# A change to a kernel

A Trainium2 kernel in raw Bass for eight cores. Each change is traced through the code before it is run; then its result is given, and at the end why.

## The inputs

From the reference program:

~~~python
kernel_name = 'mk_seq_postln_d1_jaxref_4096_dffe32'
def setup_inputs(seed: int = 0):
    np.random.seed(seed)
    _w = jnp.asarray
    def _L0_attn_setup():
        import jax, jax.numpy as jnp
        import numpy as np
        EMB_DIM = 4096
        N_HEADS = 32
        QKV_DIM = EMB_DIM // N_HEADS
        B, S = (4, 4096)
        key = jax.random.key(seed)
        ks = jax.random.split(key, 7)
        std = 1.0 / np.sqrt(EMB_DIM)
        x = jax.random.normal(ks[0], (B, S, EMB_DIM), dtype=jnp.float32)
        Wq = jax.random.normal(ks[1], (EMB_DIM, QKV_DIM, N_HEADS), dtype=jnp.float32) * std
        bq = jnp.zeros((QKV_DIM, N_HEADS), dtype=jnp.float32)
        Wk = jax.random.normal(ks[2], (EMB_DIM, QKV_DIM, 1), dtype=jnp.float32) * std
        bk = jnp.zeros((QKV_DIM, 1), dtype=jnp.float32)
        Wv = jax.random.normal(ks[3], (EMB_DIM, QKV_DIM, 1), dtype=jnp.float32) * std
        bv = jnp.zeros((QKV_DIM, 1), dtype=jnp.float32)
        return {'x': x, 'Wq': Wq, 'bq': bq, 'Wk': Wk, 'bk': bk, 'Wv': Wv, 'bv': bv}
    _L0_attn_in = _L0_attn_setup()
    def _L0_ffn_setup():
        import jax, jax.numpy as jnp
        import numpy as np
        SCALING = 32.0 / 16.0
        key = jax.random.key(seed)
        ks = jax.random.split(key, 7)
        B, T, D, O, R, E = (4, 2048, 4096, 4096, 16, 8)
        x = jax.random.normal(ks[0], (B, T, D), dtype=jnp.float32)
        base_W = jax.random.normal(ks[1], (O, D), dtype=jnp.float32) * D ** (-0.5)
        base_b = jax.random.normal(ks[2], (O,), dtype=jnp.float32) * 0.01
        router_W = jax.random.normal(ks[3], (2 * E - 1, D), dtype=jnp.float32) * D ** (-0.5)
        router_b = jax.random.normal(ks[4], (2 * E - 1,), dtype=jnp.float32) * 0.01
        A = jax.random.normal(ks[5], (E, R, D), dtype=jnp.float32) * D ** (-0.5)
        Bm = jax.random.normal(ks[6], (E, O, R), dtype=jnp.float32) * R ** (-0.5)
        assigned_idx = 0
        others = [i for i in range(E) if i != assigned_idx]
        expert_map = jnp.array([assigned_idx] * E + others, dtype=jnp.int32)
        return {'x': x, 'base_W': base_W, 'base_b': base_b, 'router_W': router_W, 'router_b': router_b, 'A': A, 'B': Bm, 'expert_map': expert_map}
    _L0_ffn_in = _L0_ffn_setup()
    _d = {
        "L0_attn_x": _L0_attn_in["x"],
        "L0_attn_Wq": _L0_attn_in["Wq"],
        "L0_attn_bq": _L0_attn_in["bq"],
        "L0_attn_Wk": _L0_attn_in["Wk"],
        "L0_attn_bk": _L0_attn_in["bk"],
        "L0_attn_Wv": _L0_attn_in["Wv"],
        "L0_attn_bv": _L0_attn_in["bv"],
        "L0_ffn_base_W": _L0_ffn_in["base_W"],
        "L0_ffn_base_b": _L0_ffn_in["base_b"],
        "L0_ffn_router_W": _L0_ffn_in["router_W"],
        "L0_ffn_router_b": _L0_ffn_in["router_b"],
        "L0_ffn_A": _L0_ffn_in["A"],
        "L0_ffn_B": _L0_ffn_in["B"],
        "L0_ffn_expert_map": _L0_ffn_in["expert_map"],
    }
    _x0 = _d["L0_attn_x"]
    _d["L0_attn_x"] = jax.random.normal(jax.random.fold_in(jax.random.key(seed), 1), (2, 8192, 4096), dtype=_x0.dtype)
    del _x0
    return _d
~~~

## The kernel

This version passes the check below. Parts that the changes do not touch are left out, as marked.

~~~python
from contextlib import ExitStack
import numpy as np
import ml_dtypes
import concourse.bass as bass
import concourse.mybir as mybir
from concourse.bass_utils import run_bass_kernel_spmd
F32 = mybir.dt.float32
BF16 = mybir.dt.bfloat16
I32 = mybir.dt.int32
AF = mybir.ActivationFunctionType
ALU = mybir.AluOpType
AX = mybir.AxisListType
NT = 2048
T = 16
NCH = 32
D = 4096
NHS = 16
HW = 256
SCALE_Q = 1.0 / float(np.sqrt(128.0))
EPS = 1e-5
NQP = 64
QC = 129
KO = NCH * QC
AHEAD = 7
SUMMED = 11
# ... lines 26 to 34 left out
    def inc(self, instr, amount=1):
        instr.then_inc(self.h, amount)
        self.n += amount
        return self.n
# ... lines 39 to 117 left out
SLOT = {h: h % 2 for h in range(14)}
SLOT[14], SLOT[15] = 2, 0
# ... lines 120 to 129 left out
W_TILE = {h: (done_step(FINAL[h - 2]) + 2) // 8 + 1 for h in (9, 10, 11, 12)}
assert max(W_TILE.values()) < T, W_TILE
SUM_AT = {9: W_TILE[9] + 1, 10: W_TILE[10] + 1}
# ... lines 133 to 143 left out
def build_program():
# ... lines 145 to 147 left out
    xt_d = dram("xt", [T, 128, D])
# ... lines 149 to 163 left out
    eye = np.eye(128, dtype=np.float32)
# ... lines 165 to 170 left out
    sel_h = nc.inline_tensor(
        np.ascontiguousarray(np.concatenate([low[:, None], 1.0 - low[:, None], m4], axis=1)), "c_sel")
# ... lines 173 to 175 left out
    with st:
        st.enter_context(nc.allow_low_precision(reason="sums in float32, rounded once as stored"))
        mk = lambda name: Sem(nc, st, name)
# ... lines 179 to 181 left out
        def place(at, *what):
            for name, n, dt in what:
                sz = n * (2 if dt is BF16 else 4)
                mem[name] = nc.alloc_sbuf_tensor_at(name, [128, n], dt, offset=at)
                at += (sz + 31) // 32 * 32
            assert at <= top, (what[-1][0], at, top)
            return at
        at = place(base0, ("xT", T * D, BF16))
        wat = at
        at = place(at, ("w0", NCH * HW, BF16), ("w1", NCH * HW, BF16))
        at = place(at, ("wr", SUMMED * HW, BF16), ("std", T, F32), ("ep2", T, F32),
                   ("p2", 2048, BF16))
        place(at - 4096, ("bqs", 32, F32))
        place(at - 4096, ("bn2", T * 54, F32), ("mv2", 2 * T, F32), ("ln2", T, F32),
              ("rs2", T, F32), ("nmn", T, F32), ("nm2", T, F32))
        regQ = at
        at = place(regQ, ("qk", T * 256, BF16))
        place(regQ, *[(f"wqs{i}", 2048, BF16) for i in range(4)])
        regT = at
        at = place(regT + 8192, ("wqk", NCH * 258, BF16), ("wv", NCH * 128, BF16),
                   ("biasqk", 256, F32))
        regV = at
        at = place(regV, ("vT", NT, BF16))
        place(at, *[(f"za{i}", HW, BF16) for i in range(NZA)])
# ... lines 206 to 212 stand in the diff
                   ("qm0", 128, BF16), ("qm1", 128, BF16), ("nm", 128, BF16),
                   ("nmsw", 128, BF16), ("tq0", 128, BF16), ("tq1", 128, BF16))
        after_attention = b1
# ... lines 216 to 221 stand in the diff
        assert b1 <= regV, (b1, regV)
        place(at, ("sr0", 512, BF16), ("sr1", 256, BF16), ("var1", T, F32), ("lnv", T, F32),
              ("rst", T, F32))
        place(at + 2048, ("idm", 128, BF16), ("idf", 128, F32),
              ("sel", 6, F32), ("sxn", T, F32), ("epsc", 1, F32), ("bvc", 1, F32),
              ("bqc", 1, F32), ("kmx", 1, F32), ("kmn", 1, F32))
        c1 = place(regT, ("btb", D, BF16), ("bb8", D, BF16))
        regC = c1
        c1 = place(regC, ("arw", NCH * 143, BF16))
        c1 = place(c1, ("ars0", 143, F32), ("ars1", 143, F32), ("ars2", 143, F32))
        assert c1 <= after_attention, (c1, after_attention)
        c2 = place(regV, ("rbb", 15, F32), ("iota", 120, BF16), ("emi", 15, I32), ("emf", 15, F32),
# ... lines 234 to 239 left out
        place(regC, ("w2", NCH * HW, BF16))
        f1 = regC + NCH * HW * 2
        place(f1, ("tm0", 512, F32), ("tm1", 512, F32), *[(f"yo{i}", 512, F32) for i in range(3)])
        w2at = regC
        w12n = (w2at - (wat + NCH * HW * 2)) // 2 + NCH * HW
        w12h = nc.alloc_sbuf_tensor_at("w12", [128, w12n], BF16, offset=wat + NCH * HW * 2)
        m = {k: v.ap() for k, v in mem.items()}
        rows = [nc.alloc_sbuf_tensor_at(f"row{t}", [128, D], BF16,
                                        offset=base0 + row_home(t) * D * 2).ap() for t in range(T)]
        y8 = [nc.alloc_sbuf_tensor_at(f"y8_{q}", [128, 512], F32,
                                      offset=base0 + 6 * D * 2 + q * 2048).ap() for q in range(8)]
        pS = [st.enter_context(nc.psum_tensor(f"pS{i}", [128, 1024], F32)).ap() for i in range(2)]
        pN = st.enter_context(nc.psum_tensor("pN", [128, 512], F32)).ap()
# ... lines 253 to 255 left out
        pV = [pN, pM]
        xT = m["xT"].rearrange("p (t c n) -> p t c n", t=T, c=NCH)
        W = [m[f"w{i}"].rearrange("p (c n) -> p c n", c=NCH) for i in range(3)]
# ... lines 259 to 263 left out
        qk = m["qk"].rearrange("p (t n) -> p t n", t=T)
        bn2 = m["bn2"].rearrange("p (t n) -> p t n", t=T)
        vT, WRt, idm, idf = m["vT"], m["wr"], m["idm"], m["idf"]
        QE = [m["qe0"], m["qe1"]]
        PB = [m["p0"], m["p1"], m["p2"]]
        KM = [[m["km00"], m["km01"]], [m["km10"], m["km11"]]]
        QM = [m["qm0"], m["qm1"]]
        low_, high_ = m["sel"][:, 0:1], m["sel"][:, 1:2]
        m4_ = [m["sel"][:, 2 + j:3 + j] for j in range(4)]
        def oT(t):
            return qk[:, t, 0:128]
        def hwT(t):
            return qk[:, t, 128:256]
        def slab(h, lo, hi):
            if h in (13, 14):
                return bass.AP(w12h, (h - 13) * (w12n - NCH * HW) + lo * HW,
                               [[w12n, 128], [HW, hi - lo], [1, HW]])
            return W[SLOT[h]][:, lo:hi, :]
        def w12(c):
            return bass.AP(w12h, c * HW, [[w12n, 128], [w12n - NCH * HW, 2], [1, HW]])
# ... lines 284 to 290 stand in the diff
        s_wr = mk("s_wr")
        s_eye = mk("s_eye")
        s_g = mk("s_g"); s_ge = mk("s_ge"); s_gd = mk("s_gd"); s_ga = mk("s_ga")
        s_bd = mk("s_bd")
        r_z = Ring(nc, st, "s_z", 4)
        r_za = Ring(nc, st, "s_za", NZA)
        s_q = mk("s_q"); s_qe = mk("s_qe"); s_vq = mk("s_vq"); s_ve = mk("s_ve")
# ... lines 298 to 303 stand in the diff
        s_ar = mk("s_ar"); s_bt = mk("s_bt"); s_c3 = mk("s_c3"); s_b8 = mk("s_b8")
        s_nmx = mk("s_nmx"); s_er = mk("s_er"); s_hw = mk("s_hw"); s_ht = mk("s_ht")
        s_hte = mk("s_hte")
        s_u = mk("s_u"); s_vv = mk("s_vv"); s_ue = mk("s_ue"); s_vve = mk("s_vve")
        s_c = mk("s_c"); s_ct = mk("s_ct"); s_ca = mk("s_ca")
        s_row = [[mk(f"s_row{t}_{i}") for i in range(2)] for t in range(6)]
        s_mv = mk("s_mv"); s_l2 = mk("s_l2"); s_r2 = mk("s_r2"); s_n2 = mk("s_n2")
        s_y = mk("s_y"); s_yv = mk("s_yv"); r_y = Ring(nc, st, "s_yd", 3); r_y8 = Ring(nc, st, "s_y8", 8)
        def w_landed(eng, h, j):
            eng.wait_ge(s_w[SLOT[h]][j].h, 16 * (TURN[h] + 1))
# ... lines 314 to 322 left out
        with nc.Block() as blk:
            @blk.gpsimd
            def _(g):
                def load_w(h):
                    s = SLOT[h]
                    if h >= 2 and h != 14:
# ... lines 329 to 347 stand in the diff
                            s_wv.inc(g.dma_start(wv[:, cs, :], wv_d[:, cs, :]), 16)
                for half in range(2):
                    cs = slice(16 * half, 16 * half + 16)
                    at_k = KO + 2048 * half
                    s_kv.inc(g.dma_start(m["wqk"][:, at_k:at_k + 2048],
                                         wk_d[:, cs, :].rearrange("p c n -> p (c n)")), 16)
# ... lines 354 to 365 left out
                def km(a):
                    if a >= 2:
                        g.wait_ge(s_s.h, 8 * (a - 1))
                    k_ = qk[:, a, 128:256]
                    s_km.inc(g.tensor_scalar(out=KM[a % 2][0], in0=k_, scalar1=low_, scalar2=high_,
                                             op0=ALU.mult, op1=ALU.add))
                    s_km.inc(g.tensor_scalar(out=KM[a % 2][1], in0=k_, scalar1=high_, scalar2=low_,
                                             op0=ALU.mult, op1=ALU.add))
# ... lines 374 to 387 left out
                def vm(H):
                    a, hf = H // 2, H % 2
                    if H >= 2:
                        g.wait_ge(s_nd.h, 4 * (H - 1))
                    dst = bass.AP(mem[f"vm{H % 2}"], 0, [[512, 128], [132, 4], [32, 4], [1, 4]])
# ... lines 393 to 398 stand in the diff
                    for h in W_TILE:
# ... lines 400 to 406 stand in the diff
                for half in range(2):
                    cs = slice(16 * half, 16 * half + 16)
                    s_ar.inc(g.dma_start(arw[:, cs, :], ar_d[:, cs, :]), 16)
                s_bt.inc(g.dma_start(m["btb"], bt_d), 16)
                s_b8.inc(g.dma_start(m["bb8"], bb_d.unsqueeze(0).to_broadcast([128, D])), 16)
# ... lines 412 to 416 left out
                for i in range(NJ * T):
# ... lines 418 to 424 left out
                    s_ca.inc(g.tensor_tensor(piece, m[f"tm{i % 2}"], piece, ALU.add))
            @blk.sync
            def _(sy):
                s_idm.inc(sy.dma_start(idm, id_h.ap()), 16)
                def store_z(k):
# ... lines 430 to 432 left out
                    ring.issue(sy, z_d[t * 128:t * 128 + 128, h * HW:h * HW + HW], m[zo])
                for k in range(NA):
                    store_z(k)
                    if k == 0:
                        s_bv.inc(sy.dma_start(m["bvc"], bv_d.unsqueeze(1)), 16)
                    if k == 40:
                        s_id.inc(sy.dma_start(idf, idf_h.ap()), 16)
                        s_id.inc(sy.dma_start(m["sel"], sel_h.ap()), 16)
# ... lines 441 to 496 left out
                    r_y8.landed(sy, i)
            @blk.tensor
            def _(te):
                def mm(k, c):
                    kind, h, t, o = JOBS[k]
# ... lines 502 to 516 stand in the diff
                        if c == 2 * h:
                            te.wait_ge(s_eye.h, h + 1)
                    if kind == "ar":
                        ins = te.matmul(out[:, 0:143], xT[:, t, c, :], arw[:, c, :],
                                        start=(c == 0), stop=(c == NCH - 1))
                        if c == NCH - 1:
                            s_g.inc(ins)
                        return
                    ins = te.matmul(out[:, 0:HW], xT[:, t, c, :], W[SLOT[h]][:, c, :],
# ... lines 526 to 528 left out
                    if kind == "d":
# ... lines 530 to 532 left out
                        ins = te.matmul(out[:, 0:HW], hwT(t), m["btb"][:, h * HW:h * HW + HW],
                                        start=False, stop=True)
                    s_g.inc(ins)
                def values(gq):
                    bank = pN if gq % 2 == 0 else pM
# ... lines 538 to 541 left out
                    for c in range(NCH):
                        ins = te.matmul(bank.rearrange("p (t n) -> p t n", t=4), wv[:, c, :],
                                        xT[:, 4 * gq:4 * gq + 4, c, :],
                                        start=(c == 0), stop=(c == NCH - 1))
                    s_vq.inc(ins)
                for k in range(NA):
# ... lines 548 to 551 left out
                    if k == NA - 12:
# ... lines 553 to 555 left out
                        s_bqp.inc(te.matmul(pN[:, 0:128], m["biasqk"][:, 0:128], idf,
# ... lines 557 to 560 left out
                for t in range(T):
                    if t >= 2:
                        te.wait_ge(s_qe.h, t - 1)
                    for c in range(NCH):
                        ins = te.matmul(pS[t % 2][:, 0:2 * QC].rearrange("p (j n) -> p j n", j=2),
                                        xT[:, t, c, :], wqk(c),
                                        start=(c == 0), stop=(c == NCH - 1))
                    s_q.inc(ins)
                def scores(n):
                    a, hf, s = n // 8, (n // 4) % 2, n % 4
                    if s == 0:
                        te.wait_ge(s_km.h, 2 * a + 2)
                        te.wait_ge(s_qx.h, 2 * a + hf + 1)
# ... lines 574 to 577 left out
                    for g in range(4):
                        r = slice(32 * g, 32 * g + 32)
                        ins = te.matmul(pC[g], KM[a % 2][hf][r, :],
                                        QE[hf][r, s * 512:s * 512 + 512], start=True, stop=True)
                    s_s.inc(ins)
                def reduce_p(n):
                    H, s = n // 4, n % 4
                    te.wait_ge(s_ex.h, 2 * n + 2)
                    if s == 0:
                        te.wait_ge(s_vm.h, H + 1)
                        if H == 0:
# ... lines 589 to 595 stand in the diff
                                        PB[n % 3][:, g * 512:g * 512 + 512],
                                        start=(s == 0), stop=(s == 3))
                    s_nd.inc(ins)
                def turn_e(H):
                    te.wait_ge(s_xt.h, H + 1)
                    if H == 0:
                        te.wait_ge(s_id.h, 32)
                        te.wait_ge(s_ve.h, 4)
                    elif H % 2 == 0:
                        te.wait_ge(s_ot.h, H // 2)
                    elif H >= 3:
                        te.wait_ge(s_vs.h, H // 2)
                    else:
                        te.wait_ge(s_dv.h, 1)
                    s_tr.inc(te.transpose(pM[:, 0:128], m[f"e{H % 2}"], idf))
                def mean_o(a):
                    te.wait_ge(s_dv.h, 2 * a + 2)
                    te.wait_ge(s_sx.h, a + 1)
                    te.matmul(pM[:, 0:128], m["onef"], m[f"ou{a % 2}"], start=True, stop=False)
                    s_mn.inc(te.matmul(pM[:, 0:128], m["sxb"], idf, start=False, stop=True))
# ... lines 616 to 622 left out
                def turn_h(t):
# ... lines 624 to 626 left out
                    else:
                        te.wait_ge(s_vs.h, T)
                    s_ht.inc(te.matmul(pM[:, 0:128], m[f"hb{t % 2}"], idm, start=True, stop=True))
                k, c = NA, 0
                for n in range(NSTEP):
                    a, i = n // 8, n % 8
                    scores(n)
                    if n >= 2 and n % 2 == 0:
                        reduce_p(n - 2)
                        reduce_p(n - 1)
                    for x in range(gemm_mms(n)):
                        mm(k, c)
# ... lines 639 to 651 stand in the diff
                reduce_p(NSTEP - 2)
                reduce_p(NSTEP - 1)
                for k in range(NB, NJOB):
                    kind, h, t, o = JOBS[k]
                    for c in range(NCH):
                        mm(k, c)
                        if k == NB and c == 8:
                            var_x(T - 2, 2 * T - 1)
                        if k == NB and c == 28:
                            turn_e(2 * T - 1)
# ... lines 662 to 670 left out
                def unit_u(t):
# ... lines 672 to 677 left out
                    for c in range(NCH):
                        if t == 0:
                            if c % 8 == 0:
                                w_landed(te, 13, c // 8)
                                w_landed(te, 14, c // 8)
                            if c == 26:
                                te.wait_ge(s_eye.h, 14)
                            if c == 28:
                                te.wait_ge(s_eye.h, 15)
# ... lines 687 to 692 left out
                def unit_v(t):
                    out = pV[t % 2][:, 0:HW]
                    if t == 0:
                        te.wait_ge(s_xt.h, 2 * T)
# ... lines 697 to 700 left out
                    for c in range(NCH):
                        if t == 0:
                            if c % 8 == 0:
                                w_landed(te, 15, c // 8)
                            if c == 30:
                                te.wait_ge(s_eye.h, 16)
                        te.matmul(out, xT[:, t, c, :], W[0][:, c, :], start=(c == 0), stop=False)
                        if t >= 2 and c in SLOTS_V:
                            slot(t, len(SLOTS_U) + SLOTS_V.index(c))
                    s_vv.inc(te.matmul(out, hwT(t), m["btb"][:, 15 * HW:16 * HW],
                                       start=False, stop=True))
                def corr(i):
# ... lines 713 to 721 left out
                    for x0, x1, fix in parts:
                        here = bank[:, x0 * HW:x1 * HW]
                        cols = slice(j * 512 + x0 * HW, j * 512 + x1 * HW)
                        ins = te.matmul(here, hwT(t), m["btb"][:, cols], start=True, stop=not fix)
                        if fix:
                            ins = te.matmul(here, oT(t), WRt[:, cols], start=False, stop=True)
                    s_c.inc(ins)
                def slot(t, q):
# ... lines 730 to 736 stand in the diff
                unit_v(1)
                for t in range(2, T):
                    unit_u(t)
                    unit_v(t)
            @blk.scalar
            def _(sc):
                def evict_z(k):
# ... lines 744 to 756 left out
                    s_ge.inc(sc.activation(zo, pF[k % 2][:, 0:HW], AF.Copy))
                def evict_v(gq):
# ... lines 759 to 761 left out
                    bank = pN if gq % 2 == 0 else pM
# ... lines 763 to 775 left out
                def deviation(a):
                    sc.wait_ge(s_vs.h, a + 1)
# ... lines 778 to 843 left out
            def _(v):
                def put(ins):
                    s_v.inc(ins)
                def own():
                    v.wait_ge(s_v.h, s_v.n)
                def eye(h):
                    w_landed(v, h, (2 * h) // 8)
                    if h == 0:
                        v.wait_ge(s_idm.h, 16)
                    if h in (13, 14):
                        at_ = bass.AP(w12h, (h - 13) * (w12n - NCH * HW) + 2 * h * HW,
                                      [[w12n, 128], [HW + 128, 2], [1, 128]])
                    else:
                        at_ = bass.AP(mem[f"w{SLOT[h]}"], 2 * h * HW,
                                      [[NCH * HW, 128], [HW + 128, 2], [1, 128]])
                    s_eye.inc(v.tensor_tensor(at_, at_, idm.unsqueeze(1).to_broadcast([128, 2, 128]),
                                              ALU.add))
                def sum_w(h, j):
                    if j == 0:
                        v.wait_ge(s_eye.h, h + 1)
                        for q in range(4):
# ... lines 865 to 870 stand in the diff
                eye(1)
                for h in range(2):
                    for j in range(4):
                        sum_w(h, j)
                for i in range(NQP):
                    for h in W_BEFORE:
                        if W_BEFORE[h] == i:
                            eye(h)
                    c, half = i // 2, i % 2
                    r_wq.landed(v, i)
                    src = m[f"wqs{i % 4}"].rearrange("p (d h) -> p d h", h=32)
                    at_q = QC * c + 64 * half
                    s_wqr.inc(v.reduce_sum(m["wqk"][:, at_q:at_q + 64], src, axis=AX.X))
                    if i == 24:
                        v.wait_ge(s_bq.h, 16)
                        put(v.reduce_sum(m["bqc"], m["bqs"], axis=AX.X))
                        own()
                        s_bqr.inc(v.tensor_copy(m["biasqk"][:, 0:128],
                                                m["bqc"].to_broadcast([128, 128])))
                    for h in W_BEFORE:
                        if i - W_BEFORE[h] in (0, 3, 6, 9):
                            sum_w(h, (i - W_BEFORE[h]) // 3)
                swap = [(x + 16) % 32 for x in range(32)]
                def prep(a):
                    q_, k_ = qk[:, a, 0:128], qk[:, a, 128:256]
                    put(v.tensor_reduce(m["kmx"], k_, axis=AX.X, op=ALU.max, negate=True))
                    put(v.tensor_reduce(m["kmn"], k_, axis=AX.X, op=ALU.min, negate=True))
                    own()
                    put(v.tensor_scalar(out=m["t1q"], in0=q_, scalar1=m["kmx"], scalar2=None,
                                        op0=ALU.mult))
                    own()
                    put(v.scalar_tensor_tensor(m["nm"], q_, m["kmn"], m["t1q"], ALU.mult, ALU.min))
                    own()
                    put(v.stream_shuffle(m["nmsw"], m["nm"], swap))
                    own()
                    put(v.tensor_scalar(out=m["tq0"], in0=m["nmsw"], scalar1=high_, scalar2=None,
                                        op0=ALU.mult))
                    put(v.tensor_scalar(out=m["tq1"], in0=m["nmsw"], scalar1=low_, scalar2=None,
                                        op0=ALU.mult))
# ... lines 910 to 917 stand in the diff
                        v.wait_ge(s_s.h, 8 * (a - 1) + 4 * hf + 4)
                    s_qx.inc(v.tensor_tensor(
                        QE[hf].rearrange("p (j d) -> p j d", j=16),
                        QM[hf].unsqueeze(1).to_broadcast([128, 16, 128]),
                        m["dmask" if a else "dmask0"].rearrange("p (j d) -> p j d", j=16),
                        ALU.mult))
                v.wait_ge(s_bqp.h, 1)
                put(v.tensor_copy(m["biasqk"][:, 0:128], pN[:, 0:128]))
                own()
# ... lines 927 to 929 left out
                for t in range(T):
                    v.wait_ge(s_q.h, t + 1)
                    put(v.tensor_scalar(out=m["sxn"][:, t:t + 1], in0=pS[t % 2][:, 128:129],
                                        scalar1=-1.0 / D, scalar2=None, op0=ALU.mult))
                    both = pS[t % 2][:, 0:2 * QC].rearrange("p (j n) -> p j n", j=2)
                    s_qe.inc(v.tensor_tensor(qk[:, t, :].rearrange("p (j n) -> p j n", j=2),
                                             both[:, :, 0:128],
                                             m["biasqk"].rearrange("p (j n) -> p j n", j=2),
                                             ALU.add))
                    if t == 2:
                        eye(7)
                    if t == 10:
                        eye(8)
                    if t in (3, 5, 7, 9):
                        sum_w(7, (t - 3) // 2)
                    if t in (11, 13):
                        sum_w(8, (t - 11) // 2)
                    if t == 12:
                        v.wait_ge(s_qe.h, T - 3)
                        v.wait_ge(s_ve.h, 4)
                        v.wait_ge(s_c2.h, 16)
                        prep(0)
                    if t >= 14:
                        expand(0, t - 14)
                v.wait_ge(s_qe.h, T)
# ... lines 955 to 972 stand in the diff
                    both = pM[:, 0:128].rearrange("p (g c) -> p g c", g=4)
                    rc = m["rc"].rearrange("p (g c) -> p g c", g=4)
                    put(v.reciprocal(rc, both[:, :, 16:32]))
# ... lines 976 to 986 stand in the diff
                def fold(a):
                    v.wait_ge(s_ot.h, a + 1)
                    v.wait_ge(s_g.h, RAWEND[a] + 1)
                    s_fold.inc(v.tensor_tensor(xT[:, a, :, :], xT[:, a, :, :],
                                               oT(a).unsqueeze(1).to_broadcast([128, NCH, 128]),
                                               ALU.add))
                def squares(a):
                    v.wait_ge(s_fold.h, a + 1)
                    if a >= 1:
                        v.wait_ge(s_vs.h, a)
                    sq, half = m["sq"], m["sr0"]
                    for i in range(2):
                        src = xT[:, a, 16 * i:16 * i + 16, :]
                        own()
                        put(v.tensor_tensor(sq.rearrange("p (c n) -> p c n", c=16), src, src,
                                            ALU.mult))
                        own()
                        put(v.tensor_tensor(sq[:, 0:1024], sq[:, 0:1024], sq[:, 1024:2048],
                                            ALU.add))
                        own()
                        if i == 0:
                            put(v.tensor_tensor(half, sq[:, 0:512], sq[:, 512:1024], ALU.add))
                        else:
                            put(v.tensor_tensor(sq[:, 0:512], sq[:, 0:512], sq[:, 512:1024],
                                                ALU.add))
                    own()
                    put(v.tensor_tensor(half, half, sq[:, 0:512], ALU.add))
                    own()
                    if a >= 1:
                        v.wait_ge(s_vr.h, a)
                    s_sq.inc(v.tensor_tensor(m["sr1"], half[:, 0:256], half[:, 256:512], ALU.add))
                    v.wait_ge(s_sq.h, a + 1)
# ... lines 1019 to 1042 stand in the diff
                    div(2 * a)
# ... lines 1044 to 1053 stand in the diff
                    if a == 0:
                        sum_w(8, 2)
                        sum_w(8, 3)
                def gate_a(t):
                    k = next(x for x in BY_AR if JOBS[x][2] == t)
                    v.wait_ge(s_g.h, k + 1)
# ... lines 1060 to 1065 left out
                    put(v.scalar_tensor_tensor(m[f"lg{t % 2}"], ars[:, 128:143],
                                               m["rst"][:, t:t + 1], m["rbb"], ALU.mult, ALU.add))
                    own()
                    s_nmx.inc(v.reduce_max(m[f"nmx{t % 2}"], m[f"lg{t % 2}"], axis=AX.X,
                                           negate=True))
                def gate_b(t):
                    ars, er = m[f"ars{t % 3}"], m[f"er{t % 2}"]
                    v.wait_ge(s_er.h, t + 1)
                    own()
                    if t >= 1:
                        v.wait_ge(s_hw.h, t)
                    put(v.reciprocal(m["rcp"], m[f"sme{t % 2}"]))
                    put(v.max(m["m8"], er))
                    own()
                    put(v.match_replace(m["rest"], m["m8"], er, 0.0))
                    own()
                    put(v.tensor_tensor(m["ps"], er, m["rest"], ALU.subtract))
                    own()
                    put(v.tensor_tensor(m["w8x"].rearrange("p (e n) -> p e n", e=8),
                                        m["oh"].rearrange("p (e n) -> p e n", e=8),
                                        m["ps"].unsqueeze(1).to_broadcast([128, 8, 15]),
                                        ALU.mult))
                    own()
                    put(v.reduce_sum(m["w8"], m["w8x"].rearrange("p (e n) -> p e n", e=8),
                                     axis=AX.X))
# ... lines 1091 to 1097 left out
                def evict_d(k):
# ... lines 1099 to 1105 left out
                    s_gd.inc(v.scalar_tensor_tensor(zo, m["bb8"][:, h * HW:h * HW + HW],
                                                    m["std"][:, t:t + 1], pF[k % 2][:, 0:HW],
                                                    ALU.mult, ALU.add))
# ... lines 1109 to 1117 left out
                put(v.tensor_copy(m["emf"], m["emi"]))
                own()
                put(v.tensor_tensor(m["oh"].rearrange("p (e n) -> p e n", e=8),
                                    m["iota"].rearrange("p (e n) -> p e n", e=8),
                                    m["emf"].unsqueeze(1).to_broadcast([128, 8, 15]),
                                    ALU.is_equal))
                own()
                put(v.tensor_scalar(out=m["oh"], in0=m["oh"], scalar1=2.0, scalar2=None,
                                    op0=ALU.mult))
                held = None
                for k in range(NB, NJOB):
# ... lines 1129 to 1131 left out
                        if held is not None:
                            gate_b(held)
                        held = t
                        if t == T - 1:
                            gate_b(t)
                    elif kind == "d":
# ... lines 1138 to 1143 stand in the diff
                    own()
                    s_mv.inc(v.bn_aggr(m["mv2"][:, 2 * t:2 * t + 2], bn2[:, t, :]))
                    v.wait_ge(s_mv.h, 2 * t + 1)
                    s_mv.inc(v.tensor_scalar(out=m["nmn"][:, t:t + 1], in0=m["mv2"][:, 2 * t:2 * t + 1],
                                             scalar1=-1.0, scalar2=None, op0=ALU.mult))
                def corr_a(i):
# ... lines 1150 to 1153 left out
                    s_ct.inc(v.scalar_tensor_tensor(m[f"tm{i % 2}"], m["bb8"][:, j * 512:j * 512 + 512],
                                                    m["std"][:, t:t + 1], pC[i % 4],
                                                    ALU.mult, ALU.add))
                def corr_b(i):
                    t, j = i // NJ, i % NJ
                    v.wait_ge(s_ca.h, i + 1)
                    put(v.bn_stats(bn2[:, t, 6 * j:6 * j + 6], rows[t][:, j * 512:j * 512 + 512]))
                def end_u(t):
                    v.wait_ge(s_u.h, t + 1)
                    dst = rows[t][:, 13 * HW:15 * HW]
                    s_ue.inc(v.scalar_tensor_tensor(dst, m["bb8"][:, 13 * HW:15 * HW],
                                                    m["std"][:, t:t + 1], pF[t % 2],
                                                    ALU.mult, ALU.add))
                    v.wait_ge(s_ue.h, t + 1)
                    put(v.bn_stats(bn2[:, t, 42:48], dst))
                def end_v(t):
                    v.wait_ge(s_vv.h, t + 1)
                    dst = rows[t][:, 15 * HW:16 * HW]
                    s_vve.inc(v.scalar_tensor_tensor(dst, m["bb8"][:, 15 * HW:16 * HW],
                                                     m["std"][:, t:t + 1], pV[t % 2][:, 0:HW],
                                                     ALU.mult, ALU.add))
                    v.wait_ge(s_vve.h, t + 1)
                    put(v.bn_stats(bn2[:, t, 48:54], dst))
# ... lines 1177 to 1262 left out
~~~

## The check

Each version is built for the chip and then run in the instruction-level simulator with its race detector on. The run must end, and the outputs must be finite and agree with the reference within bounds. A version can fail by a data race, a semaphore race, a deadlock, NaN or inf, wrong values, a read of memory that it has not written, or a refusal by the build. The simulator fills memory that was never written with NaN and refuses most reads of bytes that still belong to an earlier tile.

## Change 1, to the kernel above

~~~diff
--- before.py
+++ after.py
@@ -206,7 +206,8 @@
         at = place(at, *[(f"zo{i}", HW, BF16) for i in range(4)])
         b1 = place(regT, ("qe0", 2048, BF16), ("qe1", 2048, BF16), ("p0", 2048, BF16),
                    ("p1", 2048, BF16), ("dmask", 2048, BF16), ("vm0", 512, BF16),
-                   ("vm1", 512, BF16), ("e0", 128, F32), ("ou0", 128, F32))
+                   ("vm1", 512, BF16), ("e0", 128, F32), ("ou0", 128, F32),
+                   ("t1p", 128, F32))
         wvat = regT + 8192 + NCH * 258 * 2
         assert b1 <= wvat
         b1 = place(wvat, *[(f"km{i}{x}", 128, BF16) for i in range(2) for x in range(2)],
@@ -216,6 +217,7 @@
         place(b1, ("t1q", 128, F32))
         b1 = place(b1, ("e1", 128, F32), ("ou1", 128, F32), ("rc", 64, F32))
         place(b1, ("dmask0", 2048, BF16))
+        place(b1, ("x4", 512, F32))
         b1 = place(b1, ("sq", 2048, BF16))
         assert b1 <= wvat + NCH * 128 * 2
         b1 = place(b1, ("onef", 128, F32), ("oneb", 128, BF16), ("sxb", 128, F32))
@@ -284,7 +286,7 @@
         s_id = mk("s_id"); s_idm = mk("s_idm"); s_bq = mk("s_bq"); s_bqr = mk("s_bqr"); s_bqp = mk("s_bqp")
         s_bqk = mk("s_bqk"); s_bv = mk("s_bv"); s_kv = mk("s_kv"); s_wv = mk("s_wv"); s_one = mk("s_one")
         s_x = [mk(f"s_x{t}") for t in range(T)]
-        s_x0 = [mk(f"s_x0_{j}") for j in range(4)]
+        s_x0 = [mk(f"s_x0_{j}") for j in range(2)]
         s_w = [[mk(f"s_w{i}_{j}") for j in range(4)] for i in range(3)]
         r_wq = Ring(nc, st, "s_wq", 4)
         s_wqr = mk("s_wqr")
@@ -298,6 +300,8 @@
         s_c2 = mk("s_c2"); s_pz = mk("s_pz")
         s_km = mk("s_km"); s_vm = mk("s_vm"); s_qx = mk("s_qx"); s_s = mk("s_s")
         s_ex = mk("s_ex"); s_nd = mk("s_nd"); s_xt = mk("s_xt"); s_tr = mk("s_tr")
+        s_xp = mk("s_xp"); s_kx = mk("s_kx"); s_nm = mk("s_nm"); s_sh = mk("s_sh"); s_qm = mk("s_qm")
+        s_pp = mk("s_pp")
         s_dv = mk("s_dv"); s_mn = mk("s_mn"); s_sx = mk("s_sx"); s_ot = mk("s_ot"); s_fold = mk("s_fold")
         s_sq = mk("s_sq"); s_vr = mk("s_vr"); s_vs = mk("s_vs"); s_lnv = mk("s_lnv")
         s_std = mk("s_std"); s_v = mk("s_v")
@@ -329,19 +333,24 @@
                         before = [x for x in range(h) if SLOT[x] == s][-1]
                         g.wait_ge(s_g.h, FINAL[before] + 1)
                         if before < SUMMED:
-                            g.wait_ge(s_wr.h, 4 * (before + 1))
+                            g.wait_ge(s_wr.h, 8 * (before + 1))
                     for j in range(4):
                         s_w[s][j].inc(g.dma_start(slab(h, 8 * j, 8 * j + 8),
                                                   wt_d[h, :, 8 * j:8 * j + 8, :]), 16)
                 for j in range(4):
-                    s_x0[j].inc(g.dma_start(xT[:, 0, 8 * j:8 * j + 8, :],
-                                            xt_d[0, :, 1024 * j:1024 * j + 1024]), 16)
+                    if j % 2 == 0:
+                        s_x0[j // 2].inc(g.dma_start(xT[:, 0, 8 * j:8 * j + 16, :],
+                                                     xt_d[0, :, 1024 * j:1024 * j + 2048]), 16)
                     s_w[0][j].inc(g.dma_start(W[0][:, 8 * j:8 * j + 8, :],
                                               wt_d[0, :, 8 * j:8 * j + 8, :]), 16)
-                s_x[1].inc(g.dma_start(xT[:, 1, :, :], xt_d[1]), 16)
+                def load_x(t):
+                    for i in range(2):
+                        s_x[t].inc(g.dma_start(xT[:, t, 16 * i:16 * i + 16, :],
+                                               xt_d[t, :, 2048 * i:2048 * i + 2048]), 16)
+                load_x(1)
                 load_w(1)
                 for t in range(2, T):
-                    s_x[t].inc(g.dma_start(xT[:, t, :, :], xt_d[t]), 16)
+                    load_x(t)
                     if t == 3:
                         for half in range(2):
                             cs = slice(16 * half, 16 * half + 16)
@@ -393,6 +402,31 @@
                     src = vT[:, a * 128:a * 128 + 128].rearrange(
                         "p (g f s j) -> p f s g j", g=4, f=2, s=4)[:, hf]
                     s_vm.inc(g.tensor_copy(dst, src))
+                def shift(a):
+                    q_ = qk[:, a, 0:128]
+                    g.wait_ge(s_kx.h, 2 * a)
+                    if a >= 2:
+                        g.wait_ge(s_sh.h, a - 1)
+                    s_pp.inc(g.tensor_scalar(out=m["t1p"], in0=q_, scalar1=m["kmx"], scalar2=None,
+                                             op0=ALU.mult))
+                    g.wait_ge(s_pp.h, s_pp.n)
+                    s_nm.inc(g.scalar_tensor_tensor(m["nm"], q_, m["kmn"], m["t1p"], ALU.mult,
+                                                    ALU.min))
+                def merge(a):
+                    q_ = qk[:, a, 0:128]
+                    g.wait_ge(s_sh.h, a)
+                    s_pp.inc(g.tensor_scalar(out=m["tq0"], in0=m["nmsw"], scalar1=high_, scalar2=None,
+                                             op0=ALU.mult))
+                    s_pp.inc(g.tensor_scalar(out=m["tq1"], in0=m["nmsw"], scalar1=low_, scalar2=None,
+                                             op0=ALU.mult))
+                    g.wait_ge(s_pp.h, s_pp.n)
+                    g.wait_ge(s_qx.h, 2 * a)
+                    s_qm.inc(g.scalar_tensor_tensor(QM[0], q_, low_, m["tq0"], ALU.mult, ALU.add))
+                    s_qm.inc(g.scalar_tensor_tensor(QM[1], q_, high_, m["tq1"], ALU.mult, ALU.add))
+                def spread_sx(a):
+                    if a >= 1:
+                        g.wait_ge(s_mn.h, a)
+                    s_sx.inc(g.tensor_copy(m["sxb"], m["sxn"][:, a:a + 1].to_broadcast([128, 128])))
                 vm(0)
                 vm(1)
                 for a in range(T):
@@ -400,7 +434,11 @@
                         if W_TILE[h] == a:
                             load_w(h)
                     if a + 1 < T:
+                        shift(a + 1)
+                        merge(a + 1)
                         km(a + 1)
+                    spread_sx(a)
+                    if a + 1 < T:
                         vm(2 * a + 2)
                         vm(2 * a + 3)
                 g.wait_ge(s_nd.h, NSTEP)
@@ -502,15 +540,15 @@
                     out = pF[k % 2]
                     if c == 0:
                         if k < 32 and t > 0:
-                            te.wait_ge(s_x[t].h, 16)
+                            te.wait_ge(s_x[t].h, 32)
                         if k >= 2:
                             evicted(te, k - 2)
                         if o:
                             te.wait_ge(s_fold.h, t + 1)
                         if kind == "ar" and t == 0:
                             te.wait_ge(s_ar.h, 32)
-                    if k == 0 and c % 8 == 0:
-                        te.wait_ge(s_x0[c // 8].h, 16)
+                    if k == 0 and c % 16 == 0:
+                        te.wait_ge(s_x0[c // 16].h, 16)
                     if h is not None and k == FIRST[h]:
                         if c % 8 == 0:
                             w_landed(te, h, c // 8)
@@ -589,7 +627,7 @@
                             te.wait_ge(s_pz.h, 6)
                             te.wait_ge(s_ve.h, 4)
                         else:
-                            te.wait_ge(s_xt.h, H)
+                            te.wait_ge(s_xp.h, H)
                     for g in range(4):
                         b = (s * 4 + g) * 32
                         ins = te.matmul(pN[32 * g:32 * g + 32, :], m[f"vm{H % 2}"][:, b:b + 32],
@@ -639,13 +677,14 @@
                         c += 1
                         if c == NCH:
                             k, c = k + 1, 0
-                        if x == 9:
+                        if x == 16:
                             if i == 1 and a >= 1:
                                 turn_e(2 * a - 1)
+                            if i == 5:
+                                turn_e(2 * a)
+                        if x == 9:
                             if i == 2 and a >= 1:
                                 mean_o(a - 1)
-                            if i == 5:
-                                turn_e(2 * a)
                             if i == 0 and a >= 2:
                                 var_x(a - 2, 2 * a - 1)
                 assert k == NB and c == 0
@@ -730,7 +769,7 @@
                     todo = corr_jobs(t)
                     if q < len(todo):
                         corr(todo[q])
-                te.wait_ge(s_wr.h, 4 * SUMMED)
+                te.wait_ge(s_wr.h, 8 * SUMMED)
                 unit_u(0)
                 unit_u(1)
                 unit_v(0)
@@ -865,6 +904,14 @@
                             w_landed(v, h, q)
                     src = W[SLOT[h]][:, :, 64 * j:64 * j + 64].rearrange("p c n -> p n c")
                     s_wr.inc(v.reduce_sum(WRt[:, h * HW + 64 * j:h * HW + 64 * j + 64], src,
+                                          axis=AX.X), 2)
+                def sum_eighth(h, j):
+                    if j == 0:
+                        v.wait_ge(s_eye.h, h + 1)
+                        for q in range(4):
+                            w_landed(v, h, q)
+                    src = W[SLOT[h]][:, :, 32 * j:32 * j + 32].rearrange("p c n -> p n c")
+                    s_wr.inc(v.reduce_sum(WRt[:, h * HW + 32 * j:h * HW + 32 * j + 32], src,
                                           axis=AX.X))
                 v.memset(m["epsc"], EPS)
                 eye(0)
@@ -910,8 +957,20 @@
                     own()
                     put(v.scalar_tensor_tensor(QM[0], q_, low_, m["tq0"], ALU.mult, ALU.add))
                     put(v.scalar_tensor_tensor(QM[1], q_, high_, m["tq1"], ALU.mult, ALU.add))
+                def bounds(a):
+                    k_ = qk[:, a, 128:256]
+                    s_kx.inc(v.tensor_reduce(m["kmx"], k_, axis=AX.X, op=ALU.max, negate=True))
+                    s_kx.inc(v.tensor_reduce(m["kmn"], k_, axis=AX.X, op=ALU.min, negate=True))
+                def swap_rows(a):
+                    v.wait_ge(s_nm.h, a)
+                    if a == 1:
+                        own()
+                    s_sh.inc(v.stream_shuffle(m["nmsw"], m["nm"], swap))
                 def expand(a, hf):
-                    own()
+                    if a == 0:
+                        own()
+                    else:
+                        v.wait_ge(s_qm.h, 2 * (a - 1) + 1 + hf)
                     if a == 1 and hf == 0:
                         v.wait_ge(s_c2.h, 32)
                     if a >= 1:
@@ -955,18 +1014,15 @@
                 for i in range(NA - NZA, NA):
                     r_za.landed(v, i)
                 def extract(H):
-                    e = m[f"e{H % 2}"]
                     v.wait_ge(s_nd.h, 4 * H + 4)
-                    put(v.tensor_scalar(out=e, in0=pN[:, 0:128], scalar1=m4_[0], scalar2=None,
-                                        op0=ALU.mult))
-                    for j in range(1, 4):
-                        own()
-                        ins = v.scalar_tensor_tensor(e, pN[:, j * 128:j * 128 + 128], m4_[j], e,
-                                                     ALU.mult, ALU.add)
-                        if j < 3:
-                            put(ins)
-                        else:
-                            s_xt.inc(ins)
+                    own()
+                    s_xp.inc(v.tensor_tensor(m["x4"].rearrange("p (d j) -> p j d", j=4),
+                                             pN.rearrange("p (j d) -> p j d", j=4),
+                                             m["sel"][:, 2:6].unsqueeze(2).to_broadcast([128, 4, 128]),
+                                             ALU.mult))
+                    v.wait_ge(s_xp.h, H + 1)
+                    s_xt.inc(v.reduce_sum(m[f"e{H % 2}"],
+                                          m["x4"].rearrange("p (d j) -> p d j", j=4), axis=AX.X))
                 def div(H):
                     a, hf = H // 2, H % 2
                     v.wait_ge(s_tr.h, H + 1)
@@ -976,11 +1032,6 @@
                     own()
                     ou = m[f"ou{a % 2}"].rearrange("p (g f c) -> p f g c", g=4, f=2)[:, hf]
                     s_dv.inc(v.tensor_tensor(ou, both[:, :, 0:16], rc, ALU.mult))
-                    if hf == 0:
-                        if a >= 1:
-                            v.wait_ge(s_mn.h, a)
-                        s_sx.inc(v.tensor_copy(m["sxb"],
-                                               m["sxn"][:, a:a + 1].to_broadcast([128, 128])))
                 def finish_o(a):
                     v.wait_ge(s_mn.h, a + 1)
                     s_ot.inc(v.tensor_tensor(oT(a), m[f"ou{a % 2}"], pM[:, 0:128], ALU.add))
@@ -1019,24 +1070,27 @@
                 def variance(a):
                     v.wait_ge(s_vr.h, a + 1)
                     s_vs.inc(v.tensor_copy(m["var1"][:, a:a + 1], pM[:, 0:1]))
-                    v.wait_ge(s_vs.h, a + 1)
-                    put(v.tensor_scalar(out=m["ep2"][:, a:a + 1], in0=m["var1"][:, a:a + 1],
-                                        scalar1=EPS / D, scalar2=EPS * EPS, op0=ALU.mult,
-                                        op1=ALU.add))
                 for a in range(T):
                     if a >= 1:
                         extract(2 * a - 1)
+                    if a + 1 < T:
+                        bounds(a + 1)
+                    if a >= 1:
+                        expand(a, 1)
                     if a >= 2:
                         variance(a - 2)
                     if a >= 1:
-                        expand(a, 1)
-                    if a >= 1:
                         div(2 * a - 1)
                     if a + 1 < T:
-                        prep(a + 1)
+                        swap_rows(a + 1)
                     if a >= 1:
                         finish_o(a - 1)
                         fold(a - 1)
+                    for h in SUM_AT:
+                        if SUM_AT[h] <= a < SUM_AT[h] + 4:
+                            if a == SUM_AT[h]:
+                                eye(h)
+                            sum_eighth(h, 2 * (a - SUM_AT[h]))
                     extract(2 * a)
                     if a + 1 < T:
                         expand(a + 1, 0)
@@ -1044,10 +1098,8 @@
                     if a >= 1:
                         squares(a - 1)
                     for h in SUM_AT:
-                        if a == SUM_AT[h]:
-                            eye(h)
                         if SUM_AT[h] <= a < SUM_AT[h] + 4:
-                            sum_w(h, a - SUM_AT[h])
+                            sum_eighth(h, 2 * (a - SUM_AT[h]) + 1)
                     for h in (11, 12):
                         if a == min(W_TILE[h] + 1, T - 1):
                             eye(h)
@@ -1138,6 +1190,9 @@
                         evict_d(k)
                     if k == NB + 5:
                         variance(T - 1)
+                        v.wait_ge(s_vs.h, T)
+                        put(v.tensor_scalar(out=m["ep2"], in0=m["var1"], scalar1=EPS / D,
+                                            scalar2=EPS * EPS, op0=ALU.mult, op1=ALU.add))
                     if kind == "d" and t == 9:
                         eye(13)
                 def norm(t):
~~~

### Trace

1. The hunks.
   - New `t1p` (512 bytes) after `ou0`. New `x4` (2048 bytes) at `b1`, over `dmask0` and `sq`.
   - `s_x0` goes from 4 to 2 semaphores. Tile loads become two DMAs each, with waits of 32.
   - New `s_xp`, `s_kx`, `s_nm`, `s_sh`, `s_qm`, `s_pp`.
   - `s_wr` is counted in eighths (`sum_w` adds 2, `sum_eighth` adds 1).
   - GpSimd gains `shift`, `merge`, `spread_sx`. Vector gains `bounds`, `swap_rows`.
   - `extract` becomes one multiply plus a reduce. `reduce_p` waits on `s_xp`. `turn_e` moves to `x == 16`.
   - `variance` loses the `ep2` write, done once at the end. `eye(9)` and `eye(10)` come earlier.

2. Space. From `regT`: five buffers of 4096, two of 1024, then 512+512+512 give 24064, below `wvat` at 8192+16512=24704. At `wvat`: 2560 to `after_attention`, 3840 after `rc`. `x4` covers 3840..5888 and `sq` 3840..7936, within 8192.

3. First owners of those bytes. `t1p` lies on `wqk`. `shift(1)` waits `s_kx` 2, which Vector raises after `v.wait_ge(s_qe.h, T)`, so the projections are finished. `x4` lies on `dmask0`, read by `expand(0,1)`. `extract(0)` waits `s_nd` 4; `reduce_p(3)` is issued at n=4 behind `scores(4)`, which waits `s_qx` 2, so that read is over.

4. `x4` against `sq`. Does a multiply overwrite live `sq`? `squares` reads `sq` last in a `put`, and `extract` calls `own()` first. In the other direction, `squares(a-1)` follows `div(2a)`, which waits `s_tr` 2a+1, hence `turn_e`, hence `s_xt`: the reduce has read `x4`. Two successive extracts also have a `div` between them. Ordered both ways.

5. `extract` operands. `pN` is the only PSUM input; `sel[:, 2:6]` broadcast to [128,4,128] is SBUF, and output and result are F32. The x4 layout is d*4+j, summed over j: the old masked sum. The next group writes `pN` after `te.wait_ge(s_xp.h, H)`, raised by the only reader of `pN` in `extract(H-1)`, so no bank conflict arises. `v.wait_ge(s_xp.h, H + 1)` covers the Vector read-after-write that the Trainium skill's VectorE page warns of.

6. Input loads. `s_x[t]` receives 16+16 and the wait is 32, the full total, as the DMA page requires of a shared semaphore. Tile 0: j=0 brings chunks 0..15 and j=2 chunks 16..31; PE waits at c=0 and c=16. Other waits on `s_x`, if any, are left out; PE itself waits 32 for t=1..15 in its first 32 jobs.

7. `shift(a)`. `kmx` and `kmn`: does `bounds(2)` overwrite them while `shift(1)` reads? `swap_rows(1)` precedes it on Vector and waits `s_nm` 1, raised after both reads. For `bounds(1)`, `prep(0)` had `own()` after its reads. `nm` and `t1p`: from a=2 `s_sh` a-1 says the shuffle has read `nm`, and that shuffle waited for `s_nm`. At a=1, `prep(0)` waited for its shuffle before Vector reached `bounds(1)`. GpSimd's `t1p` read-after-write is closed by `g.wait_ge(s_pp.h, s_pp.n)`.

8. `merge(a)`. `nmsw` comes under `s_sh` a. `tq0` and `tq1` of the previous trip: `swap_rows(a)` follows `expand(a-1,1)`, which waits `s_qm` 2(a-1), both merges done. At a=1, `if a == 1: own()` covers `prep(0)`'s readers. `QM` waits `s_qx` 2a, so both expansions of a-1 have read it. `expand(a,0)` waits 2(a-1)+1 and `expand(a,1)` 2a: matching counts for a=1 (1, 2) and a=15 (29, 30). `finish_o(a)` overwrites `q_` a tile later, after both. All operands are SBUF and lane-wise; the skill does not list GpSimd's `scalar_tensor_tensor` either way.

9. `spread_sx(a)` reads `sxn`, written by Vector under `s_v`. Is that write ordered for GpSimd? `merge(1)` waits `s_sh` 1, behind the `own()` of `swap_rows(1)`. `sxb` lies on `biasqk`, whose last reader raised `s_qe` 16, waited before. Reuse waits `s_mn` a. At a=15 it still runs, being outside the first `if`.

10. Deadlock, middle tile a=5. PE step 40 needs `s_qx` 11 (`expand(5,0)`, Vector tile 4), then issues the reduces giving `s_nd` 40. GpSimd's `vm(11)` and Vector's `extract(9)` proceed. `bounds(6)` releases `shift(6)`; `expand(5,1)` needs `merge(5)`, from GpSimd's preceding trip. `div(9)` needs `turn_e(9)` at step 41, which needs `variance(3)`, ahead of it on Vector. `swap_rows(6)` needs `shift(6)`; `merge(6)` follows. `mean_o(4)` at step 42 needs `spread_sx(4)`, from the previous trip. `spread_sx(5)` then needs that `mean_o`. No cycle. At a=0 `s_mn` is not waited for; at a=15 there is no `shift`.

11. `load_w` now precedes `shift`, on which Vector's `swap_rows` depends. `W_TILE` places the load after the step that finishes `FINAL`, in an earlier tile, so no cycle comes from `s_g`. The `s_wr` waits: h=9 needs 64, h=10 needs 72 (8(2), 8(3) in tile 0), h=11 needs 80, complete once head 9's sums end in tile `W_TILE[9]+4`, and h=12 needs 88, complete once head 10's sums end in tile `W_TILE[10]+4`. Could head 10's first eighth supply the 80th count before 9's last? Only if the two ranges overlap; the tile numbers rest on left-out lines. Even then the load comes two heads later.

12. `turn_e` at `x == 16` is reached only if `gemm_mms(n)` exceeds 16 at i=1 and 5. The function is left out, so the printed lines cannot settle it.

13. `eye(9)` earlier: its load was issued one GpSimd trip before. `ep2`: `v.wait_ge(s_vs.h, T)` precedes one write over all of `var1`; a later `own()` precedes the `s_mv` increments. Dropping the `s_vs` wait inside `variance` leaves `turn_e`'s own wait guarding `pM`.

14. Late overlays: `arw` covers `t1p`, but GpSimd has by then waited `s_sh` 15, after the last use. `ars*` cover `tq0`, `tq1` behind `s_qm` 30.

15. Weighing: no fault is established. The riskiest new access is `x4` sharing bytes with `sq`, closed by `own()` in `extract` and by `div`'s `s_tr` wait. Residual risk lies in `gemm_mms` and the `s_wr` tile overlap. The forecast is a pass.

Verdict before the run: it passes the check (chance of passing: 77 in 100).

### Result

The version was refused by the build.

~~~text
ValueError: I-414: Engine Pool is invalid for TensorScalarPtr instruction. Must be DVE. A scalar_tensor_tensor runs only on the Vector engine (DVE), and the compiler refuses the program. Use nc.vector.scalar_tensor_tensor
  line 1308, in kernel: nc = build_program()
  line 328, in build_program: @blk.gpsimd
  line 437, in _: shift(a + 1)
  line 413, in shift: s_nm.inc(g.scalar_tensor_tensor(m["nm"], q_, m["kmn"], m["t1p"], ALU.mult,
~~~

## Trying a fix

The message says that a `scalar_tensor_tensor` runs only on the Vector engine, while `shift(a + 1)` issues one on Pool to write `nm`. Line 413 is that call, reached from line 437. The change moved this work from `prep` to GpSimd and kept the instruction form. The same slip stands twice in `merge`, for `QM[0]` and `QM[1]`, where the build would stop next. Step 8 left this question open. A repair that stays on Pool has to split each call into a per-partition multiply and a two-tensor operation; `km` and the `piece` addition show printed Pool calls of both kinds. The split adds a read-after-write on Pool, so the multiply must be counted in `s_pp` before the wait. Moving the calls back to Vector would undo the change's purpose. No new buffer is needed: rounding to BF16 keeps order, so the minimum is unchanged, and multiplying by the zero-or-one selectors is exact.

~~~diff
--- before.py
+++ after.py
@@ -410,7 +410,8 @@
                     s_pp.inc(g.tensor_scalar(out=m["t1p"], in0=q_, scalar1=m["kmx"], scalar2=None,
                                              op0=ALU.mult))
+                    s_pp.inc(g.tensor_scalar(out=m["nm"], in0=q_, scalar1=m["kmn"], scalar2=None,
+                                             op0=ALU.mult))
                     g.wait_ge(s_pp.h, s_pp.n)
-                    s_nm.inc(g.scalar_tensor_tensor(m["nm"], q_, m["kmn"], m["t1p"], ALU.mult,
-                                                    ALU.min))
+                    s_nm.inc(g.tensor_tensor(m["nm"], m["t1p"], m["nm"], ALU.min))
                 def merge(a):
                     q_ = qk[:, a, 0:128]
@@ -420,8 +421,12 @@
                     s_pp.inc(g.tensor_scalar(out=m["tq1"], in0=m["nmsw"], scalar1=low_, scalar2=None,
                                              op0=ALU.mult))
+                    g.wait_ge(s_qx.h, 2 * a)
+                    s_pp.inc(g.tensor_scalar(out=QM[0], in0=q_, scalar1=low_, scalar2=None,
+                                             op0=ALU.mult))
+                    s_pp.inc(g.tensor_scalar(out=QM[1], in0=q_, scalar1=high_, scalar2=None,
+                                             op0=ALU.mult))
                     g.wait_ge(s_pp.h, s_pp.n)
-                    g.wait_ge(s_qx.h, 2 * a)
-                    s_qm.inc(g.scalar_tensor_tensor(QM[0], q_, low_, m["tq0"], ALU.mult, ALU.add))
-                    s_qm.inc(g.scalar_tensor_tensor(QM[1], q_, high_, m["tq1"], ALU.mult, ALU.add))
+                    s_qm.inc(g.tensor_tensor(QM[0], QM[0], m["tq0"], ALU.add))
+                    s_qm.inc(g.tensor_tensor(QM[1], QM[1], m["tq1"], ALU.add))
                 def spread_sx(a):
                     if a >= 1:
~~~

No printed Pool line then uses the refused form. `s_nm` still gains one per `shift` and `s_qm` two per `merge`, so the Vector waits keep their counts. Each intermediate is complete before it is read, and the `s_qx` wait now precedes the first write of `QM`. The new risk is a refusal of `ALU.min` in a Pool `tensor_tensor`. The first refusal may also hide a fault around `gemm_mms`, `W_TILE` or the `s_wr` wait. A pass is more likely than not. Chance of passing: 72 in 100.

The patched version was refused by the build.

~~~text
AssertionError: tensor_tensor on nc.gpsimd: min with in0 dt.float32, in1 dt.bfloat16 and out dt.bfloat16 has no Pool-engine datapath: with a floating-point out the Pool engine runs only pow, or add, subtract and mult on floating-point inputs (neuron-cc: NCC_IBIR766 "the Pool engine only supports pow/add/subtract/mult for float TensorTensor", or NCC_IXCG966 / NCC_IXCG083 when in0 is a 32- or 64-bit integer); use nc.vector.tensor_tensor
  line 1313, in kernel: nc = build_program()
  line 328, in build_program: @blk.gpsimd
  line 442, in _: shift(a + 1)
  line 415, in shift: s_nm.inc(g.tensor_tensor(m["nm"], m["t1p"], m["nm"], ALU.min))
~~~

### A second try, on top of the first

The first refusal is gone: the multiply into `nm` builds. The first patch fell short, because its replacement used `ALU.min` in a Pool `tensor_tensor`. The message allows only pow, add, subtract and mult there with a floating-point output; `t1p` is float32, `nm` bfloat16, as in0 and in1. Line 415 is that call, reached from line 442. The two `ALU.add` calls in `merge` are of an allowed kind. The minimum therefore has to run on Vector. A small return is the one `scalar_tensor_tensor` that `prep` already uses, placed in `swap_rows` before the shuffle that reads `nm`. GpSimd keeps the `kmx` multiply and all of `merge`, and raises `s_nm` on `t1p`. Vector must wait for its own write before the shuffle; `put` and `own()` supply this and also cover the old wait at `a == 1`.

~~~diff
--- before.py
+++ after.py
@@ -408,10 +408,6 @@
                     if a >= 2:
                         g.wait_ge(s_sh.h, a - 1)
-                    s_pp.inc(g.tensor_scalar(out=m["t1p"], in0=q_, scalar1=m["kmx"], scalar2=None,
+                    s_nm.inc(g.tensor_scalar(out=m["t1p"], in0=q_, scalar1=m["kmx"], scalar2=None,
                                              op0=ALU.mult))
-                    s_pp.inc(g.tensor_scalar(out=m["nm"], in0=q_, scalar1=m["kmn"], scalar2=None,
-                                             op0=ALU.mult))
-                    g.wait_ge(s_pp.h, s_pp.n)
-                    s_nm.inc(g.tensor_tensor(m["nm"], m["t1p"], m["nm"], ALU.min))
                 def merge(a):
                     q_ = qk[:, a, 0:128]
@@ -969,6 +965,7 @@
                 def swap_rows(a):
                     v.wait_ge(s_nm.h, a)
-                    if a == 1:
-                        own()
+                    put(v.scalar_tensor_tensor(m["nm"], qk[:, a, 0:128], m["kmn"], m["t1p"],
+                                               ALU.mult, ALU.min))
+                    own()
                     s_sh.inc(v.stream_shuffle(m["nmsw"], m["nm"], swap))
                 def expand(a, hf):
~~~

Pool is left with multiplies and additions only. `s_nm` 1 per tile orders `t1p` before Vector reads it, and `s_sh` a-1 orders that read before `t1p` is rewritten. `kmn` is read and rewritten on Vector with an `own()` between, and `kmx` is covered by `s_nm`. No space is added. What remains is a hidden fault in the rest of the change, mainly the left-out `gemm_mms` and tile numbers behind `s_wr`. A pass is likely. Chance of passing: 82 in 100.

The patched version passed the check.

The run confirms that the patched version builds and passes; it was not run on a chip. It does not test the `own()` in `swap_rows` alone. The patch cures the fault but takes `nm`'s `kmn` multiply and minimum off GpSimd. "Pool is left with multiplies and additions only" is false: `vm` and `spread_sx` issue `g.tensor_copy`. The first try's "zero-or-one selectors" guesses at left-out lines that define `low`. No other place needs mending.

## Why change 1 failed

An engine must support both the instruction and, for some instructions, its operation. The build's own rule, given in its refusals, keeps a fused scalar-and-tensor instruction on Vector. Before the change these operations were issued by `v` in `prep`, which is what protected them. The second rule limits a Pool operation on two tensors with floating-point output to a short list of arithmetic; a minimum is outside it, while the additions in `merge` are inside.

On a chip. The build refuses this version, so no program exists and nothing reaches a chip.

The trace in hindsight. Step 8 is where the forecast failed. It wrote "All operands are SBUF and lane-wise; the skill does not list GpSimd's `scalar_tensor_tensor` either way", and passed on. That checked memory and shape, then treated a question it had left open as permission. Step 7 analysed `shift`'s ordering without asking whether Pool may run its last instruction.

The printed code gave a warning: every `scalar_tensor_tensor` in the printed lines of the kernel before the change is issued by `v`, while the printed GpSimd arithmetic there is `tensor_scalar`, `tensor_copy` and `tensor_tensor`. The one printed `g.tensor_tensor` there uses `ALU.add`, so it gave no precedent for the `ALU.min` of the first try either. The open question belonged in step 15, which named only the `x4` overlay, `gemm_mms` and the `s_wr` overlap. The patched version passed with those parts unchanged, so none of them failed the check.

To carry over. When a change moves an instruction from Vector to GpSimd, check that the opcode, its ALU operation and its dtypes are allowed there, beyond the operands' memory: a fused `scalar_tensor_tensor` is refused on Pool, and so is a `tensor_tensor` with `ALU.min` and a floating-point output, while `tensor_scalar` with `ALU.mult` and `tensor_tensor` with `ALU.add` are accepted in this kernel.
